# Pacing of the GpSimd indirect gathers of selected key rows: completion waits replaced by short scratch writes between gathers

A Trainium2 kernel in raw Bass, reviewed for correctness before it was run.

## The reference

~~~python
import numpy as np
import jax
import jax.numpy as jnp
def _softmax(x, axis=-1):
    return jax.nn.softmax(x, axis=axis)
def _gelu(x):
    return jax.nn.gelu(x, approximate=True)
def _silu(x):
    return jax.nn.silu(x)
def _sigmoid(x):
    return jax.nn.sigmoid(x)
def _layernorm(x, axis=-1, eps=1e-05):
    m = jnp.mean(x, axis=axis, keepdims=True)
    v = jnp.var(x, axis=axis, keepdims=True)
    return (x - m) / jnp.sqrt(v + eps)
def _scatter_add(tgt, idx, src, axis=0):
    return tgt.at[idx].add(src)
def _segment_sum(src, seg, n):
    return jax.ops.segment_sum(src, seg, n)
kernel_name = 'mk_seq_postln_d2_jaxref_r8_0f54eb'
def setup_inputs(seed: int=0):
    np.random.seed(seed)
    _w = jnp.asarray
    def _L0_attn_setup():
        import jax, jax.numpy as jnp
        import numpy as np
        B, L = (2, 128)
        D_MODEL, D_CKV, D_CQ = (128, 32, 64)
        N_HEAD, D_HEAD, D_ROPE = (8, 64, 32)
        N_IDX_HEAD = 4
        K_TS, LW = (96, 64)
        ROPE_BASE = 10000.0
        def _pope(x, angles):
            cos, sin = (jnp.cos(angles), jnp.sin(angles))
            mu1, mu2 = jnp.split(jax.nn.softplus(x), 2, axis=-1)
            return jnp.concatenate([mu1 * cos - mu2 * sin, mu1 * sin + mu2 * cos], axis=-1)
        def _forward(x, W_dkv, W_uk, W_uv, W_dq, W_uq, W_qr, W_kr, W_out, idx_wq, idx_wk, idx_w, raw_delta):
            B_, L_, _ = x.shape
            c_kv = x @ W_dkv
            q_i = (x @ idx_wq).reshape(B_, L_, N_IDX_HEAD, D_HEAD)
            k_i = x @ idx_wk
            s_i = jax.nn.relu(jnp.einsum('bthd,bsd->bths', q_i, k_i))
            I = jnp.einsum('bths,h->bts', s_i, idx_w)
            qpos = jnp.arange(L_)[:, None]
            kpos = jnp.arange(L_)[None, :]
            local = (kpos >= qpos - LW + 1) & (kpos <= qpos)
            causal = kpos > qpos
            I = jnp.where(local[None], jnp.inf, I)
            I = jnp.where(causal[None], -jnp.inf, I)
            kk = min(K_TS, L_)
            _, idx = jax.lax.top_k(I, kk)
            bi = jnp.arange(B_)[:, None, None]
            key_c = (c_kv @ W_uk)[bi, idx].reshape(B_, L_, kk, N_HEAD, D_HEAD)
            value = (c_kv @ W_uv)[bi, idx].reshape(B_, L_, kk, N_HEAD, D_HEAD)
            c_q = x @ W_dq
            query_c = (c_q @ W_uq).reshape(B_, L_, N_HEAD, D_HEAD)
            half = D_ROPE // 2
            theta = 1.0 / ROPE_BASE ** (2.0 * jnp.arange(half, dtype=jnp.float32) / D_ROPE)
            delta = -2.0 * jnp.pi * jax.nn.sigmoid(raw_delta)
            angles_q = jnp.arange(L_, dtype=jnp.float32)[:, None] * theta[None, :] + delta
            query_r = _pope((c_q @ W_qr).reshape(B_, L_, N_HEAD, D_ROPE), angles_q[None, :, None, :])
            kr_sel = (x @ W_kr)[bi, idx]
            angles_k = jnp.arange(kk, dtype=jnp.float32)[:, None] * theta[None, :] + delta
            key_r = _pope(kr_sel, angles_k[None, None, :, :])
            scale = (D_HEAD + D_ROPE) ** (-0.5)
            q_c = query_c.transpose(0, 2, 1, 3)
            q_r = query_r.transpose(0, 2, 1, 3)
            k_c = key_c.transpose(0, 3, 1, 2, 4)
            v = value.transpose(0, 3, 1, 2, 4)
            scores = (jnp.einsum('bhld,bhlkd->bhlk', q_c, k_c) + jnp.einsum('bhld,blkd->bhlk', q_r, key_r)) * scale
            attn = jax.nn.softmax(scores.astype(jnp.float32), axis=-1).astype(v.dtype)
            out = jnp.einsum('bhlk,bhlkd->bhld', attn, v)
            out = out.transpose(0, 2, 1, 3).reshape(B_, L_, N_HEAD * D_HEAD)
            return out @ W_out
        key = jax.random.key(seed)
        ks = jax.random.split(key, 14)
        def w(k, shape, fan_in):
            return jax.random.normal(k, shape, dtype=jnp.float32) * fan_in ** (-0.5)
        return {'x': jax.random.normal(ks[0], (B, L, D_MODEL), dtype=jnp.float32), 'W_dkv': w(ks[1], (D_MODEL, D_CKV), D_MODEL), 'W_uk': w(ks[2], (D_CKV, N_HEAD * D_HEAD), D_CKV), 'W_uv': w(ks[3], (D_CKV, N_HEAD * D_HEAD), D_CKV), 'W_dq': w(ks[4], (D_MODEL, D_CQ), D_MODEL), 'W_uq': w(ks[5], (D_CQ, N_HEAD * D_HEAD), D_CQ), 'W_qr': w(ks[6], (D_CQ, N_HEAD * D_ROPE), D_CQ), 'W_kr': w(ks[7], (D_MODEL, D_ROPE), D_MODEL), 'W_out': w(ks[8], (N_HEAD * D_HEAD, D_MODEL), N_HEAD * D_HEAD), 'idx_wq': w(ks[9], (D_MODEL, N_IDX_HEAD * D_HEAD), D_MODEL), 'idx_wk': w(ks[10], (D_MODEL, D_HEAD), D_MODEL), 'idx_w': jnp.ones((N_IDX_HEAD,), dtype=jnp.float32), 'raw_delta': jax.random.normal(ks[11], (D_ROPE // 2,), dtype=jnp.float32) * 0.1}
    _L0_attn_in = _L0_attn_setup()
    def _L0_ffn_setup():
        import math
        import jax, jax.numpy as jnp
        import numpy as np
        CAPACITY_FACTOR = 1.25
        key = jax.random.key(seed)
        ks = jax.random.split(key, 5)
        B, S, H, F, E = (4, 512, 128, 128, 32)
        scale_in = 1.0 / math.sqrt(H)
        scale_mid = 1.0 / math.sqrt(F)
        return {'x': jax.random.normal(ks[0], (B, S, H), dtype=jnp.float32), 'w_router': jax.random.normal(ks[1], (H, E), dtype=jnp.float32) * scale_in, 'w_gate': jax.random.normal(ks[2], (E, H, F), dtype=jnp.float32) * scale_in, 'w_up': jax.random.normal(ks[3], (E, H, F), dtype=jnp.float32) * scale_in, 'w_down': jax.random.normal(ks[4], (E, F, H), dtype=jnp.float32) * scale_mid}
    _L0_ffn_in = _L0_ffn_setup()
    def _L1_attn_setup():
        import jax, jax.numpy as jnp
        import numpy as np
        SHIFTS = (-32, -16, -4, -1, 1, 4, 16, 32)
        LN_EPS = 1e-05
        key = jax.random.key(seed)
        k_x, k_g, k_v, k_gm, k_bt = jax.random.split(key, 5)
        B, L, D = (4, 512, 128)
        n = len(SHIFTS) + 1
        scale = 1.0 / np.sqrt(D)
        x = jax.random.normal(k_x, (B, L, D), dtype=jnp.float32)
        gate_W = jax.random.normal(k_g, (n * D, D), dtype=jnp.float32) * scale
        value_W = jax.random.normal(k_v, (D, D), dtype=jnp.float32) * scale
        gamma = jnp.ones((D,), dtype=jnp.float32)
        beta = jnp.zeros((D,), dtype=jnp.float32)
        return {'x': x, 'gate_W': gate_W, 'value_W': value_W, 'gamma': gamma, 'beta': beta}
    _L1_attn_in = _L1_attn_setup()
    def _L1_ffn_setup():
        import jax, jax.numpy as jnp
        import numpy as np
        B, T, D = (2, 256, 128)
        E, K, H = (8, 2, 88)
        SH = 88 * 2
        EPS = 1e-20
        STD = 0.02
        key = jax.random.key(seed)
        ks = jax.random.split(key, 8)
        return {'x': jax.random.normal(ks[0], (B, T, D), jnp.float32), 'Wg': jax.random.normal(ks[1], (E, D), jnp.float32) * STD, 'W1': jax.random.normal(ks[2], (E, D, H), jnp.float32) * STD, 'W3': jax.random.normal(ks[3], (E, D, H), jnp.float32) * STD, 'W2': jax.random.normal(ks[4], (E, H, D), jnp.float32) * STD, 'Ws1': jax.random.normal(ks[5], (D, SH), jnp.float32) * STD, 'Ws3': jax.random.normal(ks[6], (D, SH), jnp.float32) * STD, 'Ws2': jax.random.normal(ks[7], (SH, D), jnp.float32) * STD}
    _L1_ffn_in = _L1_ffn_setup()
    _d = {'L0_attn_x': _L0_attn_in['x'], 'L0_attn_W_dkv': _L0_attn_in['W_dkv'], 'L0_attn_W_uk': _L0_attn_in['W_uk'], 'L0_attn_W_uv': _L0_attn_in['W_uv'], 'L0_attn_W_dq': _L0_attn_in['W_dq'], 'L0_attn_W_uq': _L0_attn_in['W_uq'], 'L0_attn_W_qr': _L0_attn_in['W_qr'], 'L0_attn_W_kr': _L0_attn_in['W_kr'], 'L0_attn_W_out': _L0_attn_in['W_out'], 'L0_attn_idx_wq': _L0_attn_in['idx_wq'], 'L0_attn_idx_wk': _L0_attn_in['idx_wk'], 'L0_attn_idx_w': _L0_attn_in['idx_w'], 'L0_attn_raw_delta': _L0_attn_in['raw_delta'], 'L0_ffn_w_router': _L0_ffn_in['w_router'], 'L0_ffn_w_gate': _L0_ffn_in['w_gate'], 'L0_ffn_w_up': _L0_ffn_in['w_up'], 'L0_ffn_w_down': _L0_ffn_in['w_down'], 'L1_attn_gate_W': _L1_attn_in['gate_W'], 'L1_attn_value_W': _L1_attn_in['value_W'], 'L1_attn_gamma': _L1_attn_in['gamma'], 'L1_attn_beta': _L1_attn_in['beta'], 'L1_ffn_Wg': _L1_ffn_in['Wg'], 'L1_ffn_W1': _L1_ffn_in['W1'], 'L1_ffn_W3': _L1_ffn_in['W3'], 'L1_ffn_W2': _L1_ffn_in['W2'], 'L1_ffn_Ws1': _L1_ffn_in['Ws1'], 'L1_ffn_Ws3': _L1_ffn_in['Ws3'], 'L1_ffn_Ws2': _L1_ffn_in['Ws2']}
    _x0 = _d['L0_attn_x']
    _d['L0_attn_x'] = jax.random.normal(jax.random.fold_in(jax.random.key(seed), 1), (1, 2048, 128), dtype=_x0.dtype)
    del _x0
    return _d
def reference(L0_attn_x, L0_attn_W_dkv, L0_attn_W_uk, L0_attn_W_uv, L0_attn_W_dq, L0_attn_W_uq, L0_attn_W_qr, L0_attn_W_kr, L0_attn_W_out, L0_attn_idx_wq, L0_attn_idx_wk, L0_attn_idx_w, L0_attn_raw_delta, L0_ffn_w_router, L0_ffn_w_gate, L0_ffn_w_up, L0_ffn_w_down, L1_attn_gate_W, L1_attn_value_W, L1_attn_gamma, L1_attn_beta, L1_ffn_Wg, L1_ffn_W1, L1_ffn_W3, L1_ffn_W2, L1_ffn_Ws1, L1_ffn_Ws3, L1_ffn_Ws2):
    def _L0_attn_ref(x, W_dkv, W_uk, W_uv, W_dq, W_uq, W_qr, W_kr, W_out, idx_wq, idx_wk, idx_w, raw_delta):
        import jax, jax.numpy as jnp
        import numpy as np
        B, L = (2, 128)
        D_MODEL, D_CKV, D_CQ = (128, 32, 64)
        N_HEAD, D_HEAD, D_ROPE = (8, 64, 32)
        N_IDX_HEAD = 4
        K_TS, LW = (96, 64)
        ROPE_BASE = 10000.0
        def _pope(x, angles):
            cos, sin = (jnp.cos(angles), jnp.sin(angles))
            mu1, mu2 = jnp.split(jax.nn.softplus(x), 2, axis=-1)
            return jnp.concatenate([mu1 * cos - mu2 * sin, mu1 * sin + mu2 * cos], axis=-1)
        def _forward(x, W_dkv, W_uk, W_uv, W_dq, W_uq, W_qr, W_kr, W_out, idx_wq, idx_wk, idx_w, raw_delta):
            B_, L_, _ = x.shape
            c_kv = x @ W_dkv
            q_i = (x @ idx_wq).reshape(B_, L_, N_IDX_HEAD, D_HEAD)
            k_i = x @ idx_wk
            s_i = jax.nn.relu(jnp.einsum('bthd,bsd->bths', q_i, k_i))
            I = jnp.einsum('bths,h->bts', s_i, idx_w)
            qpos = jnp.arange(L_)[:, None]
            kpos = jnp.arange(L_)[None, :]
            local = (kpos >= qpos - LW + 1) & (kpos <= qpos)
            causal = kpos > qpos
            I = jnp.where(local[None], jnp.inf, I)
            I = jnp.where(causal[None], -jnp.inf, I)
            kk = min(K_TS, L_)
            _, idx = jax.lax.top_k(I, kk)
            bi = jnp.arange(B_)[:, None, None]
            key_c = (c_kv @ W_uk)[bi, idx].reshape(B_, L_, kk, N_HEAD, D_HEAD)
            value = (c_kv @ W_uv)[bi, idx].reshape(B_, L_, kk, N_HEAD, D_HEAD)
            c_q = x @ W_dq
            query_c = (c_q @ W_uq).reshape(B_, L_, N_HEAD, D_HEAD)
            half = D_ROPE // 2
            theta = 1.0 / ROPE_BASE ** (2.0 * jnp.arange(half, dtype=jnp.float32) / D_ROPE)
            delta = -2.0 * jnp.pi * jax.nn.sigmoid(raw_delta)
            angles_q = jnp.arange(L_, dtype=jnp.float32)[:, None] * theta[None, :] + delta
            query_r = _pope((c_q @ W_qr).reshape(B_, L_, N_HEAD, D_ROPE), angles_q[None, :, None, :])
            kr_sel = (x @ W_kr)[bi, idx]
            angles_k = jnp.arange(kk, dtype=jnp.float32)[:, None] * theta[None, :] + delta
            key_r = _pope(kr_sel, angles_k[None, None, :, :])
            scale = (D_HEAD + D_ROPE) ** (-0.5)
            q_c = query_c.transpose(0, 2, 1, 3)
            q_r = query_r.transpose(0, 2, 1, 3)
            k_c = key_c.transpose(0, 3, 1, 2, 4)
            v = value.transpose(0, 3, 1, 2, 4)
            scores = (jnp.einsum('bhld,bhlkd->bhlk', q_c, k_c) + jnp.einsum('bhld,blkd->bhlk', q_r, key_r)) * scale
            attn = jax.nn.softmax(scores.astype(jnp.float32), axis=-1).astype(v.dtype)
            out = jnp.einsum('bhlk,bhlkd->bhld', attn, v)
            out = out.transpose(0, 2, 1, 3).reshape(B_, L_, N_HEAD * D_HEAD)
            return out @ W_out
        return _forward(x, W_dkv, W_uk, W_uv, W_dq, W_uq, W_qr, W_kr, W_out, idx_wq, idx_wk, idx_w, raw_delta)
    def _L0_ffn_ref(x, w_router, w_gate, w_up, w_down):
        import math
        import jax, jax.numpy as jnp
        import numpy as np
        CAPACITY_FACTOR = 1.25
        B, S, H = x.shape
        E = w_gate.shape[0]
        T = B * S
        C = int(math.ceil(CAPACITY_FACTOR * T / E))
        xt = x.reshape(T, H)
        logits = xt @ w_router
        probs = jax.nn.softmax(logits, axis=-1)
        top1 = jnp.argmax(probs, axis=-1)
        gate = jnp.take_along_axis(probs, top1[:, None], axis=1)[:, 0]
        onehot = jax.nn.one_hot(top1, E, dtype=jnp.int32)
        pos = jnp.cumsum(onehot, axis=0)[jnp.arange(T), top1] - 1
        accepted = pos < C
        slot = jnp.where(accepted, top1 * C + pos, E * C)
        buf = jnp.zeros((E * C + 1, H), dtype=x.dtype).at[slot].set(xt)
        buf = buf[:E * C].reshape(E, C, H)
        g = jnp.einsum('ech,ehf->ecf', buf, w_gate)
        u = jnp.einsum('ech,ehf->ecf', buf, w_up)
        y = jnp.einsum('ecf,efh->ech', jax.nn.silu(g) * u, w_down)
        out_tok = y.reshape(E * C, H)[jnp.clip(slot, 0, E * C - 1)]
        out_tok = jnp.where(accepted[:, None], out_tok * gate[:, None], 0.0)
        return (xt + out_tok).reshape(B, S, H)
    def _L1_attn_ref(x, gate_W, value_W, gamma, beta):
        import jax, jax.numpy as jnp
        import numpy as np
        SHIFTS = (-32, -16, -4, -1, 1, 4, 16, 32)
        LN_EPS = 1e-05
        B, L, D = x.shape
        n = len(SHIFTS) + 1
        v = jnp.einsum('bld,ed->ble', x, value_W)
        stacked = jnp.stack([v] + [jnp.roll(v, -s, axis=1) for s in SHIFTS], axis=2)
        gates = jax.nn.sigmoid(jnp.einsum('bld,ed->ble', x, gate_W))
        gates = gates.reshape(B, L, n, D)
        out = jnp.sum(stacked * gates, axis=2)
        mu = jnp.mean(out, axis=-1, keepdims=True)
        var = jnp.mean(jnp.square(out - mu), axis=-1, keepdims=True)
        return (out - mu) * jax.lax.rsqrt(var + LN_EPS) * gamma + beta
    def _L1_ffn_ref(x, Wg, W1, W3, W2, Ws1, Ws3, Ws2):
        import jax, jax.numpy as jnp
        import numpy as np
        B, T, D = (2, 256, 128)
        E, K, H = (8, 2, 88)
        SH = 88 * 2
        EPS = 1e-20
        STD = 0.02
        b, t, d = x.shape
        n = b * t
        xf = x.reshape(n, d)
        gates = jax.nn.softmax(xf @ Wg.T, axis=-1)
        top_v, top_i = jax.lax.top_k(gates, K)
        masked = jnp.zeros_like(gates).at[jnp.arange(n)[:, None], top_i].set(top_v)
        masked = masked / (masked.sum(-1, keepdims=True) + EPS)
        h = jnp.einsum('nd,edh->enh', xf, W1)
        g = jnp.einsum('nd,edh->enh', xf, W3)
        y = jnp.einsum('enh,ehd->end', jax.nn.silu(h) * g, W2)
        routed = jnp.einsum('ne,end->nd', masked, y)
        shared = jax.nn.silu(xf @ Ws1) * (xf @ Ws3) @ Ws2
        return (routed + shared).reshape(b, t, d)
    x = L0_attn_x
    x = _layernorm(x + _L0_attn_ref(x, L0_attn_W_dkv, L0_attn_W_uk, L0_attn_W_uv, L0_attn_W_dq, L0_attn_W_uq, L0_attn_W_qr, L0_attn_W_kr, L0_attn_W_out, L0_attn_idx_wq, L0_attn_idx_wk, L0_attn_idx_w, L0_attn_raw_delta), axis=-1)
    x = _layernorm(x + _L0_ffn_ref(x, L0_ffn_w_router, L0_ffn_w_gate, L0_ffn_w_up, L0_ffn_w_down), axis=-1)
    x = _layernorm(x + _L1_attn_ref(x, L1_attn_gate_W, L1_attn_value_W, L1_attn_gamma, L1_attn_beta), axis=-1)
    x = _layernorm(x + _L1_ffn_ref(x, L1_ffn_Wg, L1_ffn_W1, L1_ffn_W3, L1_ffn_W2, L1_ffn_Ws1, L1_ffn_Ws3, L1_ffn_Ws2), axis=-1)
    return x
_drawn_inputs = setup_inputs
def setup_inputs(seed=0):
    import zlib
    import numpy as np
    out = dict(_drawn_inputs(seed))
    spreads = {'L0_attn_idx_w': (1.0, 0.2), 'L1_attn_gamma': (1.0, 0.2), 'L1_attn_beta': (0.0, 0.1)}
    factors = {'L0_attn_raw_delta': 8.0,
     'L1_ffn_Wg': 8.0,
     'L1_ffn_W1': 8.0,
     'L1_ffn_W3': 8.0,
     'L1_ffn_W2': 8.0,
     'L1_ffn_Ws1': 8.0,
     'L1_ffn_Ws3': 8.0,
     'L1_ffn_Ws2': 8.0}
    for name, (base, spread) in spreads.items():
        noise = np.random.default_rng([zlib.crc32(name.encode()), seed]).standard_normal(out[name].shape)
        drawn = base * np.exp(spread * noise) if base else spread * noise
        out[name] = jnp.asarray(drawn.astype(out[name].dtype))
    for name, factor in factors.items():
        out[name] = (out[name] * factor).astype(out[name].dtype)
    return out
~~~

## The kernel before

This version passed the check below.

Parts that the change does not touch are left out, as marked.

~~~python
from contextlib import ExitStack
import numpy as np
import concourse.bass as bass
from concourse import mybir
F32 = mybir.dt.float32
BF16 = mybir.dt.bfloat16
F16 = mybir.dt.float16
U32 = mybir.dt.uint32
ALU = mybir.AluOpType
ACT = mybir.ActivationFunctionType
P = 128
L = 2048
D = 128
NT = L // P
CKV, CQ = 32, 64
NH, DH, DR = 8, 64, 32
HALF = DR // 2
NIH = 4
KTS, LW = 96, 64
NSEL = KTS - LW
SCALE = (DH + DR) ** -0.5
ROPE_BASE = 10000.0
QB = 16
NB = P // QB
GPB = 4
NG = NB * GPB
WIN = QB + LW
NS = P + WIN
PAD = LW
BIG = 1.0e30
LOW = -3.0e38
E0, C0 = 32, 80
NSLOT = E0 * C0
EG = 4
NEG = E0 // EG
NXB = 4
NEW = 5
ONE_HOT = (1, 2, 3, 4)
KTM = max(ONE_HOT, default=0) + 1
KW = 3 * DR
GW = GPB * KW
RING_G, RING_X, RING_W = 21, 3, 4
RING = RING_G + RING_X + RING_W
NVS, NOH = 7, 6
LAG_S, LAG_M, LAG_E, LAG_R, LAG_N, LAG_T, LAG_W = 1, 2, 3, 4, 5, 6, 7
LAG_SCATTER = 6
FIXED = LW // QB
WARM_TILE, WARM_K, WARM_P, WARM_T = 10, 2, 1, 0
SHIFTS = (0, -32, -16, -4, -1, 1, 4, 16, 32)
NGATE = len(SHIFTS)
ROLL = 32
E1, H1 = 8, 88
HID = (E1 + 2) * H1
NHB = -(-HID // P)
HLAST = HID - P * (NHB - 1)
BLOCKS = (NHB - 1,) + tuple(range(NHB - 1))
WR = 32
CH = 512
NCH = L // CH
TPC = CH // P
LN_EPS = 1e-5
SUM_EPS = 1e-20
def keys_of(t):
    return P if t == 0 else P * t + LW
def chunks_of(t):
    return -(-keys_of(t) // CH)
def ring_order(n):
    return sum(1 for m in range(n) if m // NB not in ONE_HOT)
def gathered(o):
    return 64 * (o // RING + (1 if o % RING >= FIXED else 0))
def hot_order(n):
    return sum(1 for m in range(n) if m // NB in ONE_HOT)
def key_tiles(n):
    t, b = divmod(n, NB)
    return -(-(P * t + QB * (b + 1) - LW) // P)
def hot_tiles(n):
    return sum(key_tiles(m) for m in range(n) if m // NB in ONE_HOT)
def chunk_base(t):
    return sum(chunks_of(u) for u in range(t))
N0, N1 = -2 * NB, NT * NB + 2 * NB + 3
STAGES = {"add": (1, 0, 1), "norm_scale": (2, 0, 1), "normalize": (3, 0, 1), "x1_t": (5, 1, 2), "x1_copy": (6, 1, 2),
          "router": (7, 1, 2), "route": (8, 1, 2), "gate_exp": (9, 1, 2), "cumulate": (9, 1, 2), "count": (10, 1, 2),
          "place": (10, 0, 2)}
WARM_TAIL = {1: 3, 2: 3, 3: 3, 4: 3, 5: 3, 6: 3, 8: 2, 9: 2, 10: 1, 12: 1, 14: 2, 15: 1}
def stage_step(stage, t):
    step, last_but_one, last = STAGES[stage]
    return NB * (t + 2) + step - (last if t == NT - 1 else last_but_one if t == NT - 2 else 0)
TILE_AT = {stage: {stage_step(stage, t): t for t in range(NT)} for stage in STAGES}
INDEX_END = NB * (NT - 2) - -1
START_ROOM = 1.1
TOP_STEPS = 12
def index_plan():
    items = [("sum", 1, c) for c in range(chunks_of(1))]
    for t in range(1, NT):
        nxt = chunks_of(t + 1) if t + 1 < NT else 0
        at = [TOP_STEPS if t == 1 else (c + 1) * TOP_STEPS // (nxt + 1) for c in range(nxt)]
        for k in range(TOP_STEPS):
            items.append(("top", t, k))
            items += [("sum", t + 1, c) for c in range(nxt) if at[c] == k + 1]
    def cost(item):
        kind, t, i = item
        if kind == "sum":
            return 3 * 1.16 * min(CH, keys_of(t) - CH * i) / 1000 + 0.2
        return (1.04 * keys_of(t) / 1000 + 0.07) if i < TOP_STEPS - 1 else 0.1
    other = (0.0, 0.9, 1.9, 1.3, 0.0, 0.6, 0.0, 0.8)
    def hot(n):
        return 0.25 * key_tiles(n) + 0.2 if n // NB in ONE_HOT else 0.0
    def lay(level):
        plan, done_at, top_end, n, left = {}, {0: N0}, {0: N0}, N0 + 2, 0.0
        for item in items:
            m = chunk_base(item[1]) + item[2]
            first = N0
            if item[0] == "sum":
                first = done_at[m - 1] + 2 if n >= -6 else done_at[m - 2] + 2 if m >= 2 else N0
            if item[0] == "sum" and item[2] == 0 and item[1] >= 2:
                first = max(first, top_end[item[1] - 2] + 3)
            while left <= 0 or n < first:
                n += 1
                if n < 0:
                    left = min(left, 0.0) + START_ROOM
                else:
                    left = min(left, 0.0) + max(0.0, level - (0.7 if n >= 3 else 0.0) - other[n % NB] - hot(n))
            plan.setdefault(n, []).append(item)
            if item[0] == "sum":
                done_at[m] = n
            else:
                top_end[item[1]] = n
            left -= cost(item)
        return plan, done_at, n
    level = 2.0
    while lay(level)[2] > INDEX_END:
        level += 0.02
    plan, done_at, _ = lay(level)
    pairs = {}
    for t in range(2, NT):
        for c in range(chunks_of(t)):
            m = chunk_base(t) + c
            last = done_at[m] - 2
            first = max(last - 1, done_at[m - 2] if m >= 2 else N0, done_at[m - 1] - 2 if m >= 1 else N0)
            for u, n in ((0, first), (1, last)):
                pairs.setdefault(n, []).append((t, 2 * c + u))
    for t in range(1, NT):
        ready = max(n for n, its in plan.items() if ("top", t, TOP_STEPS - 1) in its)
        assert ready < NB * (t - 1) + 6 or t <= 2
    return pairs, plan
C_ID = 0
C_MASK = C_ID + P
C_MASK0 = C_MASK + NS
C_IM = C_MASK0 + NS
C_IM0 = C_IM + P
C_TRI = C_IM0 + P
C_IOTA = C_TRI + P
C_RC = C_IOTA + E0
C_RS = C_RC + HALF
C_ONES = C_RS + HALF
C_EPS = C_ONES + P
C_KEY = C_EPS + 1
C_N = C_KEY + KTM
def shape_constants():
    c = np.zeros((P, C_N), np.float32)
    c[:, C_ID:C_ID + P] = np.eye(P)
    row = np.arange(P)
    ql = row // NH
    col = np.arange(P)
    sel = (ql[:, None] % GPB) == (col[None, :] // NSEL)
    w = np.arange(WIN)
    local = (w[None, :] >= ql[:, None] + 1) & (w[None, :] <= ql[:, None] + LW)
    first = np.broadcast_to(w[None, :] < LW, (P, WIN))
    for base, loc in ((C_MASK, local), (C_MASK0, first)):
        c[:, base:base + P] = np.where(sel, 0, BIG)
        c[:, base + P:base + NS] = np.where(loc, 0, BIG)
    qi = 4 * (row % 32) + row // 32
    c[:, C_IM:C_IM + P] = np.where(col[None, :] <= qi[:, None], 0, -BIG)
    b = np.maximum(qi - (LW - 1), 0)[:, None]
    c[:, C_IM0:C_IM0 + P] = np.where(col[None, :] < b, 0, np.where(col[None, :] < b + LW, LOW, -BIG))
    c[:, C_TRI:C_TRI + P] = row[:, None] <= row[None, :]
    c[:, C_IOTA:C_IOTA + E0] = np.arange(E0)
    theta = (np.float32(1.0) / np.float32(ROPE_BASE) ** (np.float32(2.0) * np.arange(HALF, dtype=np.float32)
                                                        / np.float32(DR))).astype(np.float32)
    rank = ((LW + row % NSEL).astype(np.float32)[:, None] * theta[None, :]).astype(np.float64)
    c[:, C_RC:C_RC + HALF] = np.cos(rank)
    c[:, C_RS:C_RS + HALF] = np.sin(rank)
    c[:, C_ONES:C_ONES + P] = 1.0
    c[:, C_EPS] = LN_EPS
    c[:, C_KEY:C_KEY + KTM] = row[:, None] + P * np.arange(KTM)[None, :]
    q = np.arange(L)
    tq = (q.astype(np.float32)[:, None] * theta[None, :]).astype(np.float64)
    tk = q[:, None] * theta[None, :].astype(np.float64)
    tl = tq + np.maximum(q - (LW - 1), 0)[:, None] * theta[None, :].astype(np.float64)
    tab = np.stack([np.cos(tq), np.sin(tq), np.cos(tl), np.sin(tl), np.cos(tk), np.sin(tk)], 1)
    tab = tab.reshape(NT, P, 6, HALF).transpose(1, 2, 0, 3)
    return c, np.ascontiguousarray(tab.reshape(P, 6 * NT * HALF)).astype(np.float32)
def program(nc, dram, out):
    with ExitStack() as ctx:
        def sb(name, shape, dt=F32):
            return ctx.enter_context(nc.sbuf_tensor(name, shape, dt))
        def sem(name):
            return ctx.enter_context(nc.semaphore(name))
        key_rows_h = nc.dram_tensor("key_rows", (L, DR + CKV), F32, kind="Internal")
        key_rows = key_rows_h.ap()
        val_rows_h = nc.dram_tensor("val_rows", (PAD + L, CKV), F32, kind="Internal")
        val_rows = val_rows_h.ap()
        idx_rows = nc.dram_tensor("idx_rows", (max(len(ONE_HOT), 1), P, NSEL), F16, kind="Internal").ap()
        xslots = nc.dram_tensor("xslots", (NSLOT, D), F32, kind="Internal").ap()
        yslots = nc.dram_tensor("yslots", (NSLOT, D), F32, kind="Internal").ap()
        cst = sb("cst", [P, C_N])
        ident = cst[:, C_ID:C_ID + P]
        ones = cst[:, C_ONES:C_ONES + P]
        tab = sb("tab", [P, 6, NT, HALF])
        rot = sb("rot", [P, 6, NT, HALF])
        rtmp = sb("rtmp", [P, 2, NT, HALF])
        rank_tab = sb("rank_tab", [P, 2, 2, HALF])
        raw = sb("raw", [P, HALF + 1])
        dlt = sb("dlt", [P, 8, HALF + 1])
        xT = sb("xT", [P, L])
        xr = sb("xr", [P, NT, D])
        w_idxq = sb("w_idxq", [P, 2 * P])
        w_idxk = sb("w_idxk", [P, P])
        w_kv = sb("w_kv", [P, DR + CKV])
        w_dq = sb("w_dq", [P, CQ])
        w_first = sb("w_first", [P, NH * (CQ + 2 * CKV + D)])
        w_uqT, w_ukT, w_uvT, w_out = (
            w_first[0:DH, NH * a:NH * (a + n)].rearrange("p (h n) -> p h n", h=NH)
            for a, n in ((0, CQ), (CQ, CKV), (CQ + CKV, CKV), (CQ + 2 * CKV, D)))
        w_q = sb("w_q", [CQ, 2 * NH * DR])
        w_vo = sb("w_vo", [2 * CKV, NH // 2, D])
        w_i = sb("w_i", [P, NIH])
        w_router = sb("w_router", [P, E0])
        kiT = sb("kiT", [P, L])
        qiT = sb("qiT", [P, 2, L])
        cq_region = sb("cq_region", [P, L])
        cqT = cq_region[0:CQ, :]
        klocT = sb("klocT", [P, PAD + L])
        kmu = sb("kmu", [P, NT, DR])
        G = sb("G", [P, 2 * NG * P])
        ring = [G[:, GW * i:GW * (i + 1)].rearrange("p (j n) -> p j n", j=GPB) for i in range(RING_G)]
        ring += [xT[:, GW * i:GW * (i + 1)].rearrange("p (j n) -> p j n", j=GPB) for i in range(RING_X)]
        ring += [w_first[:, GW * i:GW * (i + 1)].rearrange("p (j n) -> p j n", j=GPB) for i in range(RING_W)]
        at = 2 * NG * P - NT * (DR + CKV) - NT * P
        grow = G[:, at:at + NT * (DR + CKV)].rearrange("p (t n) -> p t n", t=NT)
        lrow = G[:, at + NT * (DR + CKV):].rearrange("p (t n) -> p t n", t=NT)
        ring_clear = at // GW
        vs = [xT[:, GW * RING_X + P * i:GW * RING_X + P * (i + 1)].rearrange("p (j n) -> p j n", j=GPB)
              for i in range(NVS)]
        idxf = sb("idxf", [P, NSEL], U32)
        idx = sb("idx", [P, NT, NG], U32)
        R = sb("R", [P, 2, NIH, CH])
        SC = sb("SC", [P, 2, L])
        top = sb("top", [P, 4, 8])
        QF = sb("QF", [P, NH, P])
        qe = sb("qe", [P, NH, 2, HALF])
        qmu = sb("qmu", [P, NH, 2, HALF])
        qt = sb("qt", [P, 4, NH * 2, HALF])
        Q = sb("Q", [P, 2, P, NH])
        KT = sb("KT", [P, 2, GPB, P])
        S = sb("S", [P, 2, NS])
        PR = sb("PR", [P, 4, 2 * P])
        PT = sb("PT", [P, 2, 2 * P])
        V = sb("V", [WIN, 2, NB, CKV])
        ot_region = sb("ot_region", [P, 2 * NB * QB * NH])
        OT = ot_region[0:2 * CKV, 0:NH * P].rearrange("p (a h b q) -> p a h b q", a=2, h=NH // 2, b=NB)
        nmin = sb("nmin", [P, 2])
        psumr = sb("psumr", [P, 4])
        rinv = sb("rinv", [P, 2])
        xa = sb("xa", [P, D])
        stats = sb("stats", [P, TPC, 6])
        mv = sb("mv", [P, TPC, 2])
        lnv = sb("lnv", [P, 2, TPC])
        x1 = sb("x1", [P, 4, D])
        x1T = sb("x1T", [P, P])
        r8 = sb("r8", [P, 8])
        r8i = sb("r8i", [P, 8], U32)
        rex = sb("rex", [P, E0])
        rlog = sb("rlog", [P, E0])
        rsm = sb("rsm", [P, 8])
        onehot = sb("onehot", [P, E0])
        ohsum = sb("ohsum", [P, E0])
        rjunk = sb("rjunk", [P, E0])
        gm = sb("gm", [P, NT])
        slot_in = sb("slot_in", [P, NT], U32)
        slot_out = sb("slot_out", [P, NT], U32)
        zrow = sb("zrow", [P, 5 * P])
        one_hot = [tab[:, :, :, :].rearrange("p a t f -> p (a t f)")[:, CH // 2 * i:CH // 2 * (i + 1)].bitcast(BF16)
                   for i in range(NOH)]
        idx_all = [rtmp[:, i, :, :].rearrange("p t f -> p (t f)").bitcast(F16) for i in range(2)]
        parts = KTM * KW // 2
        kmu_flat = kmu[:, :, :].rearrange("p t f -> p (t f)")
        key_part = [v.bitcast(BF16).rearrange("p (t n) -> p t n", t=KTM) for v in
                    (kmu_flat[:, 0:parts], kmu_flat[:, parts:2 * parts], zrow[:, 0:parts])]
        rank_t = zrow[:, parts:parts + NSEL]
        key_rest = zrow[:, parts + NSEL:parts + NSEL + KTM * (DR + CKV)].rearrange("p (t n) -> p t n", t=KTM)
        idx_half = [zrow[:, 5 * P - NSEL // 2 * (i + 1):5 * P - NSEL // 2 * i].bitcast(F16)
                    for i in range(len(ONE_HOT))]
        w_value = kiT[:, 0:D]
        w_gates = kiT[:, D:D * (1 + NGATE)]
        EW = 3 * EG * D
        w_ex = [region[:, EW * i:EW * (i + 1)].rearrange("p (w e n) -> p w e n", w=3, e=EG)
                for region, i in ((qiT[:, :, :].rearrange("p a n -> p (a n)"), 0),
                                  (qiT[:, :, :].rearrange("p a n -> p (a n)"), 1),
                                  (R[:, :, :, :].rearrange("p a h n -> p (a h n)"), 0),
                                  (R[:, :, :, :].rearrange("p a h n -> p (a h n)"), 1),
                                  (tab[:, :, :, :].rearrange("p a t f -> p (a t f)"), 0))]
        w_up = xT[:, 0:2 * HID].rearrange("p (a n) -> p a n", a=2)
        w_down = cq_region[:, 0:NHB * D].rearrange("p (e n) -> p e n", e=NHB)
        gamma = cq_region[:, NHB * D:(NHB + 1) * D]
        beta = cq_region[:, (NHB + 1) * D:(NHB + 2) * D]
        w_g8 = cq_region[:, (NHB + 2) * D:(NHB + 2) * D + E1]
        at = (NHB + 2) * D + E1
        spread_f = cq_region[0:WR, at:at + (NHB - 1) * P // 2]
        ident_f = cq_region[:, at + (NHB - 1) * P // 2:at + (NHB - 1) * P // 2 + P // 2]
        psK = ctx.enter_context(nc.psum_tensor("psK", [P, CH], F32))
        psX = ctx.enter_context(nc.psum_tensor("psX", [P, CH], F32))
        psS = [ctx.enter_context(nc.psum_tensor(f"psS{i}", [P, CH], F32)) for i in range(2)]
        psP = ctx.enter_context(nc.psum_tensor("psP", [P, CH], F32))
        psI = [ctx.enter_context(nc.psum_tensor(f"psI{i}", [P, CH], F32)) for i in range(2)]
        psM = ctx.enter_context(nc.psum_tensor("psM", [P, CH], F32))
        PX = psX[:, 0:P]
        PY = psS[1][:, 3 * P:4 * P]
        names = """ld_cst ld_tab ld_x ld_x2 ld_w ld_raw ld_late zeroed zslots kv_mm
            w_mm w_cp kproj kproj_cp rope_p lat_row key_l mu lrot kr_out val_out g_rot lT lT_cp rope rope_a
            i_mm i_relu i_first comb im topk idx_ready q_mm q_e q_chain qf_a q_t q_cp
            k_t k_ev s_mm s_min p_exp p_t p_cp pv orec p_nrm o_cp v_ld
            y_mm bn ln_a x1_n x1d x1_t x1_cp lg_mm lg_e rt_a rt cum_mm lg_cp rte plc slots_ready ld_l1
# ... lines 324 to 326 left out
        s_sct = [sem(f"s_sct{i}") for i in range(4)]
        s_g = [sem(f"s_g{i}") for i in range(RING)]
        s_ib = [sem(f"s_ib{i}") for i in range(2)]
        index_pairs, index_steps = index_plan()
# ... lines 331 to 351 left out
        CHUNKS = L // CH
# ... lines 353 to 355 left out
        again += [(s["v_ld"], 16 * (NT + 4)), (s["ix_w"], 64 * len(ONE_HOT)), (s["ld_w"], 16 * 7), (s["ld_x2"], 16)]
        again += [(s_g[i], 64 * len(range(i + RING, len(ring_block), RING))) for i in range(FIXED)]
        again += [(s["ld_raw"], 16), (s["ld_tab"], 16)]
        flat = G[:, :]
# ... lines 360 to 384 left out
        with nc.Block() as block:
            @block.sync
            def _(sp):
# ... lines 388 to 399 left out
                sp.dma_start(w_uqT[:, :, :], dram["W_uqT"]).then_inc(s["ld_late"], 16)
                sp.dma_start(w_ukT[:, :, :], dram["W_ukT"]).then_inc(s["ld_late"], 16)
                sp.dma_start(w_uvT[:, :, :], dram["W_uvT"]).then_inc(s["ld_late"], 16)
                sp.dma_start(w_out[:, :, :], dram["W_out"]).then_inc(s["ld_late"], 16)
                sp.dma_start(w_q[:, NH * CKV:], dram["W_qr"]).then_inc(s["ld_late"], 16)
                sp.dma_start(w_router[:, :], dram["w_router"]).then_inc(s["ld_late"], 16)
                sp.dma_start(xr[:, :, :], dram["x"]).then_inc(s["ld_late"], 16)
                sp.wait_ge(s["zeroed"], 1)
                sp.dma_start(val_rows[0:PAD, :], zrow[0:PAD, 0:CKV]).then_inc(s["val_out"], 16)
                for i in range(4):
                    n = NSLOT // 4
                    sp.dma_start(xslots[n * i:n * (i + 1), :].rearrange("(p r) d -> p (r d)", p=P),
                                 zrow[:, :]).then_inc(s["zslots"], 16)
                sp.wait_ge(s["mu"], 5)
                sp.wait_ge(s["zeroed"], 5)
                sp.wait_ge(s["lat_row"], 4)
                sp.dma_start(key_rows.rearrange("(t p) d -> p t d", p=P), grow).then_inc(s["kr_out"], 16)
                sp.dma_start(val_rows[PAD:, :].rearrange("(t p) d -> p t d", p=P),
                             grow[:, :, DR:]).then_inc(s["val_out"], 16)
                sp.wait_ge(s["kr_out"], 16)
                same = bass.AP(key_rows_h, LW * (DR + CKV), [[DR + CKV, NSEL], [0, FIXED * GPB], [1, DR + CKV]])
                for a in range(GPB):
                    to = G[NSEL * a:NSEL * (a + 1), 0:FIXED * GW].rearrange("r (k n) -> r k n", n=KW)
                    sp.dma_start(to[:, :, DR:], same).then_inc(s["kr_out"], 16)
                sp.wait_ge(s["val_out"], 32)
                def load_indices(t, b):
                    n = NB * t + b
                    m = hot_order(n)
                    if m >= 2:
                        sp.wait_ge(s["oh"], hot_tiles(n - 1 if b >= 1 else NB * ONE_HOT[m // NB - 1] + NB - 1))
                    else:
                        sp.wait_ge(s["lrot"], 2)
                    sp.wait_ge(s["ix_w"], 64 * (m // NB + 1))
                    row = idx_rows[m // NB, QB * b:QB * (b + 1), :].rearrange("q r -> (q r)")
                    sp.dma_start(idx_all[m % 2], row.partition_broadcast(P)).then_inc(s_ib[m % 2], 16)
                for t in range(NT):
                    if t in ONE_HOT:
                        for b in range(2):
                            load_indices(t, b)
                    if t >= 2:
                        sp.wait_ge(s["pv"], NB * (t - 1))
                    if t == 0:
                        for b in range(4):
                            sp.dma_start(V[:, 0, b, :], val_rows[PAD:PAD + WIN, :]).then_inc(s["v_ld"], 16)
                        src = bass.AP(val_rows_h, 4 * QB * CKV, [[CKV, WIN], [QB * CKV, NB - 4], [1, CKV]])
                        sp.dma_start(V[:, 0, 4:, :], src).then_inc(s["v_ld"], 16)
                    else:
                        src = bass.AP(val_rows_h, P * t * CKV, [[CKV, WIN], [QB * CKV, NB], [1, CKV]])
                        sp.wait_ge(s["v_ld"], 16 * (4 + t))
                        sp.dma_start(V[:, t % 2, :, :], src).then_inc(s["v_ld"], 16)
                    if t in ONE_HOT:
                        for b in range(2, NB):
                            load_indices(t, b)
                    if t + 1 in ONE_HOT:
                        o = ONE_HOT.index(t + 1)
                        sp.wait_ge(s["idx_ready"], t + 2)
                        to = idx_rows[o].rearrange("(g a) r -> a g r", a=GPB)
                        for a in range(GPB):
                            sp.dma_start(to[a], idx_half[o][32 * a:32 * a + 32, :]).then_inc(s["ix_w"], 16)
                sp.wait_ge(s["oh_mm"], hot_tiles(NT * NB))
                sp.wait_ge(s["i_relu"], 4 * chunk_base(NT))
                sp.wait_ge(s["comb"], 3 * chunk_base(NT))
                sp.dma_start(w_value, dram["value_W"]).then_inc(s["ld_l1"], 16)
                sp.dma_start(w_gates, dram["gate_W"]).then_inc(s["ld_l1"], 16)
                for k in range(NEW):
                    load_experts(sp, k)
                sp.wait_ge(s["q_mm"], NT)
                sp.dma_start(w_down, dram["W_hid2"]).then_inc(s["ld_l1"], 16)
                sp.dma_start(gamma, dram["gamma"]).then_inc(s["ld_l1"], 16)
                sp.dma_start(beta, dram["beta"]).then_inc(s["ld_l1"], 16)
                sp.dma_start(w_g8, dram["Wg"]).then_inc(s["ld_l1"], 16)
                sp.dma_start(spread_f, dram["spread"]).then_inc(s["ld_l1"], 16)
                sp.dma_start(ident_f, dram["ident16"]).then_inc(s["ld_l1"], 16)
                sp.wait_ge(s["pv"], NB * NT)
                sp.dma_start(w_up[:, 0, :], dram["W_hid1"]).then_inc(s["ld_l1"], 16)
                sp.dma_start(w_up[:, 1, :], dram["W_hid3"]).then_inc(s["ld_l1"], 16)
                second_sync(sp)
            @block.gpsimd
            def _(pool):
                pool.memset(zrow[:, :], 0.0).then_inc(s["zeroed"], 1)
                pool.memset(ohsum[:, :], 0.0).then_inc(s["zeroed"], 1)
                pool.memset(klocT[:, 0:PAD], 0.0).then_inc(s["zeroed"], 1)
                pool.memset(PR[:, :, NS:], 0.0).then_inc(s["zeroed"], 1)
                pool.memset(lrow[:, :, 0:2 * DR], 0.0).then_inc(s["zeroed"], 1)
                done = [0]
                def link(ins):
                    done[0] += 1
                    ins.then_inc(s["rope_p"], 1)
                    pool.wait_ge(s["rope_p"], done[0])
                pool.wait_ge(s["rope"], 6)
                pool.wait_ge(s["ld_tab"], 16)
                rotary_angles(pool, link, QF[:, 0:4, :].rearrange("p a (b f) -> p (a b) f", f=HALF).rearrange(
                    "p (a t) f -> p a t f", a=2), (2, 0))
                pool.wait_ge(s["kr_out"], 16)
                for t in range(NT):
                    if t not in ONE_HOT:
                        pool.wait_ge(s["idx_ready"], t + 1)
                        for g in range(FIXED * GPB if t == 0 else 0, NG):
                            o = ring_order(NB * t + g // GPB)
                            if g % GPB == 0 and o == ring_clear:
                                pool.wait_ge(s["lT"], NT)
                                pool.wait_ge(s["val_out"], 32)
                                pool.wait_ge(s["kb"], 7)
                            if g % GPB == 0 and o == RING_G:
                                pool.wait_ge(s["kproj"], 4 * CHUNKS)
                                pool.wait_ge(s["kv_mm"], 2)
                            if g % GPB == 0 and o == RING - RING_W:
                                pool.wait_ge(s["w_cp"], 3)
                            if g % GPB == 0 and o >= RING:
                                pool.wait_ge(s["pv"], ring_block[o - RING] + 1)
                            if g % GPB == 1 and o > FIXED:
                                pool.wait_ge(s_g[(o - 1) % RING], gathered(o - 1))
                            pool.indirect_dma_start(
                                ring[o % RING][:, g % GPB, DR:], None, key_rows,
                                bass.IndirectOffsetOnAxis(ap=idx[:, t, g:g + 1], axis=0),
                            ).then_inc(s_g[o % RING], 16)
                    if t == LAG_SCATTER:
                        pool.wait_ge(s["zslots"], 64)
                    if t >= LAG_SCATTER:
                        scatter(pool, t - LAG_SCATTER)
                for t in range(NT - LAG_SCATTER, NT):
                    scatter(pool, t)
                second_gpsimd(pool)
            @block.tensor
            def _(pe):
                warm_w = cst[:, C_TRI:C_TRI + P // 2].bitcast(BF16)
                warm_x = cst[:, C_TRI:C_TRI + P].bitcast(BF16)[:, None, :].to_broadcast([P, 2, 2 * P])
                def keep_warm(ps, count):
                    for _ in range(count):
                        pe.matmul(ps[:, :].rearrange("p (a n) -> p a n", a=2), warm_w, warm_x, start=True, stop=True,
                                  skip_group_check=True)
                def index_pair(t, u):
                    c, pair = u // 2, u % 2
                    w = min(CH, keys_of(t) - CH * c)
                    m = 2 * chunk_base(t) + u
                    if m == 0:
                        pe.wait_ge(s["kproj_cp"], 4)
                    else:
                        pe.wait_ge(s["i_relu"], 2 * m)
                    for i in range(2):
                        lhs = qiT[64 * i:64 * i + 64, pair, P * t:P * (t + 1)]
                        pe.matmul(psI[i][:, 0:w], lhs, kiT[64 * i:64 * i + 64, CH * c:CH * c + w],
                                  start=True, stop=True).then_inc(s["i_mm"], 1)
                pe.wait_ge(s["ld_w"], 16 * 7)
                pe.wait_ge(s["ld_x"], 16)
                def project(c):
                    for i, (lhs, rows) in enumerate(((w_idxk[:, :], P), (w_idxq[:, 0:P], P), (w_idxq[:, P:2 * P], P),
                                                     (w_dq[:, :], CQ))):
                        n = 4 * c + i
                        if n >= 4:
                            pe.wait_ge(s["kproj_cp"], n - 3)
                        pe.matmul(proj_banks(c)[i][0:rows, :], lhs, xT[:, CH * c:CH * (c + 1)],
                                  start=True, stop=True).then_inc(s["kproj"], 1)
                project(0)
                pe.wait_ge(s["ld_x2"], 16)
                for h in range(2):
                    for i in range(8):
                        t = 8 * h + i
                        mm = pe.matmul([psS[0], psM][h][:, 64 * i:64 * i + 64], xT[:, P * t:P * (t + 1)], w_kv[:, :],
                                       start=True, stop=True, skip_group_check=True)
                    mm.then_inc(s["kv_mm"], 1)
                for t in range(2):
                    for u in range(2):
                        index_pair(t, u)
                for c in range(1, CHUNKS):
                    project(c)
                pe.wait_ge(s["kproj_cp"], 4 * CHUNKS)
                pe.wait_ge(s["ld_late"], 16 * 7)
                for h in range(NH):
                    mm = pe.matmul(psP[0:CQ, CKV * h:CKV * (h + 1)], w_uqT[:, h, :], w_ukT[:, h, :],
                                   start=True, stop=True, skip_group_check=True)
                mm.then_inc(s["w_mm"], 1)
                for j in range(2):
                    pe.wait_ge(s["w_cp"], 1 + j)
                    for h in range(4):
                        at = CKV * (h % 2)
                        mm = pe.matmul(psP[at:at + CKV, D * (h // 2):D * (h // 2 + 1)], w_uvT[:, 4 * j + h, :],
                                       w_out[:, 4 * j + h, :], start=True, stop=True, skip_group_check=True)
                    mm.then_inc(s["w_mm"], 1)
                def q_project(t):
                    if t == 0:
                        pe.wait_ge(s["w_cp"], 3)
                        pe.wait_ge(s["kproj_cp"], 4 * CHUNKS)
                        pe.wait_ge(s["lat_row"], 4)
                        pe.wait_ge(s["mu"], 4)
                    if t >= 1:
                        pe.wait_ge(s["q_cp"], 2 * t)
                    pe.matmul(psM[:, :], cqT[:, P * t:P * (t + 1)], w_q[:, :], start=True,
                              stop=True).then_inc(s["q_mm"], 1)
                def q_transpose(t, j):
                    if j == 0:
                        pe.wait_ge(s["q_chain"], 10 * (t + 1))
                        pe.wait_ge(s["qf_a"], 3 * (t + 1))
                    else:
                        pe.wait_ge(s["q_cp"], 2 * t + 1)
                    for h in range(4):
                        mm = pe.transpose(psM[:, P * h:P * (h + 1)], QF[:, 4 * j + h, :], ident)
                    mm.then_inc(s["q_t"], 1)
                def front(n):
                    t, b = divmod(n, NB)
                    if t in ONE_HOT:
                        front_one_hot(n)
                        return
                    if n >= 1:
                        pe.wait_ge(s["k_ev"], n)
                    else:
                        pe.wait_ge(s["lT_cp"], NT // 4)
                    keep_warm(psK, WARM_TILE if b == 2 else WARM_K)
                    pe.wait_ge(s["g_rot"], ring_order(n) + 1)
                    for j in range(GPB):
                        mm = pe.transpose(psK[0:KW, P * j:P * (j + 1)], ring[ring_order(n) % RING][:, j, :], ident)
                    mm.then_inc(s["k_t"], 1)
                def front_one_hot(n):
                    kts = key_tiles(n)
                    pe.wait_ge(s["k_ev"], n)
                    pe.wait_ge(s["kb"], 7)
                    for kt in range(kts):
                        o = hot_tiles(n) + kt
                        pe.wait_ge(s["oh"], o + 1)
                        for part in range(3):
                            mm = pe.matmul(psK[0:KW, :], key_part[part][:, kt, :], one_hot[o % NOH],
                                           start=(kt == 0 and part == 0), stop=(kt == kts - 1 and part == 2),
# ... lines 622 to 666 left out
                def weighted(n):
# ... lines 668 to 677 left out
                    for j in range(GPB):
                        rows = vs[hot_order(n) % NVS][:, j, :] if t in ONE_HOT \
                            else ring[ring_order(n) % RING][:, j, 2 * DR:]
                        mm = pe.matmul(o[:, 32 * j:32 * j + 32], rows,
                                       PT[:, n % 2, 32 * j:32 * j + 32], start=False, stop=(j == GPB - 1),
# ... lines 683 to 935 left out
            def _(dve):
# ... lines 937 to 1059 left out
                def g_rotate(n):
# ... lines 1061 to 1063 left out
                    o = ring_order(n)
                    if o < FIXED:
                        dve.wait_ge(s["kr_out"], 16 + 16 * GPB)
                    else:
                        dve.wait_ge(s_g[o % RING], gathered(o))
                    slot = ring[o % RING]
                    mu = slot[:, :, None, DR:2 * DR].to_broadcast([P, GPB, 2, DR])
                    rank = rank_tab[:, :, :, :].rearrange("p a k f -> p a (k f)")[:, None, :, :]
# ... lines 1072 to 1215 left out
def second_part(nc, dram, out, ctx, sem, m, k):
# ... lines 1217 to 1221 left out
    GC = EG * C0
# ... lines 1223 to 1241 left out
    def sb(name, shape, dt=F32):
        return ctx.enter_context(nc.sbuf_tensor(name, shape, dt))
# ... lines 1244 to 1863 left out
def kernel(**inputs):
# ... lines 1865 to 1888 left out
    arrays = {
        "cst": consts,
        "tab": tables,
        "raw": np.concatenate([np.tile(raw, (P, 1)), np.tile(raw, P // HALF)[:, None]], 1),
# ... lines 1893 to 1896 left out
        "idx_w": np.tile(a("L0_attn_idx_w"), (P, 1)),
# ... lines 1898 to 1911 left out
        "gamma": np.tile(a("L1_attn_gamma"), (P, 1)),
        "beta": np.tile(a("L1_attn_beta"), (P, 1)),
# ... lines 1914 to 1922 left out
    dram = {n: nc.dram_tensor(f"in_{n}", v.shape, F32, kind="ExternalInput").ap() for n, v in arrays.items()}
    out = nc.dram_tensor("out_0", (L, D), F32, kind="ExternalOutput").ap()
# ... lines 1925 to 1928 left out
~~~

## The change

The GpSimd queue issues four indirect gathers per 16-query block into a 28-slot ring. It used to stop at the second gather of each block until the previous block's gathers had landed. The new version drops that stop and puts a short memset of a private scratch tile, `spacer`, before the second, third and fourth gather of each block. Gathers then go out at a steady rate without paying the DMA completion latency. Slot reuse is still governed by the `pv` wait, and the consumer still waits on each slot's own semaphore.

~~~diff
--- before.py
+++ after.py
@@ -43,8 +43,9 @@
 RING = RING_G + RING_X + RING_W
 NVS, NOH = 7, 6
 LAG_S, LAG_M, LAG_E, LAG_R, LAG_N, LAG_T, LAG_W = 1, 2, 3, 4, 5, 6, 7
 LAG_SCATTER = 6
+SPACE = 160
 FIXED = LW // QB
 WARM_TILE, WARM_K, WARM_P, WARM_T = 10, 2, 1, 0
 SHIFTS = (0, -32, -16, -4, -1, 1, 4, 16, 32)
 NGATE = len(SHIFTS)
@@ -209,8 +210,9 @@
         tab = sb("tab", [P, 6, NT, HALF])
         rot = sb("rot", [P, 6, NT, HALF])
         rtmp = sb("rtmp", [P, 2, NT, HALF])
         rank_tab = sb("rank_tab", [P, 2, 2, HALF])
+        spacer = sb("spacer", [P, SPACE])
         raw = sb("raw", [P, HALF + 1])
         dlt = sb("dlt", [P, 8, HALF + 1])
         xT = sb("xT", [P, L])
         xr = sb("xr", [P, NT, D])
@@ -506,10 +508,10 @@
                             if g % GPB == 0 and o == RING - RING_W:
                                 pool.wait_ge(s["w_cp"], 3)
                             if g % GPB == 0 and o >= RING:
                                 pool.wait_ge(s["pv"], ring_block[o - RING] + 1)
-                            if g % GPB == 1 and o > FIXED:
-                                pool.wait_ge(s_g[(o - 1) % RING], gathered(o - 1))
+                            if g % GPB:
+                                pool.memset(spacer[:, :], 0.0)
                             pool.indirect_dma_start(
                                 ring[o % RING][:, g % GPB, DR:], None, key_rows,
                                 bass.IndirectOffsetOnAxis(ap=idx[:, t, g:g + 1], axis=0),
                             ).then_inc(s_g[o % RING], 16)
~~~

## The check

The check is the build for the chip, then a run in the instruction-level simulator with its race detector on. The run must end, and the outputs must be finite and agree with the reference within bounds. The ways it can end:

A. it passes
B. a data race: two accesses to the same memory (SBUF, PSUM or DRAM) that nothing orders, a PSUM bank conflict among them
C. a semaphore race: a wait that different increments can meet, or an increment or clear that is not ordered with a wait and can change what the wait sees
D. deadlock or hang: instructions wait on each other for ever, whether the build finds the cycle, the simulator stops, or the run times out
E. NaN or inf turns up in an output or on the way
F. wrong values: finite, but they differ from the reference by more than the check allows
G. a read of memory that was never written or still holds another tile's data, or an access out of bounds
H. the build refuses the kernel: no space, an operand or instruction that the hardware rules do not allow, or a check of the builder such as low-precision accumulation
I. the chip stops the program with an error

## The review, before the run

**What the removed wait protected.** `pool.wait_ge(s_g[(o - 1) % RING], gathered(o - 1))` told GpSimd only that the previous block's gathers had landed. Three things could have relied on that.

- *Ring slots.* A slot is rewritten only after `pool.wait_ge(s["pv"], ring_block[o - RING] + 1)`. That is downstream of the DVE's `dve.wait_ge(s_g[o % RING], gathered(o))` for the old contents, so the old gather has landed and been consumed. First uses are guarded by `o == ring_clear` (5120 // 384 = 13), `o == RING_G` (21) and `o == RING - RING_W` (24). These sit on `g % GPB == 0` and are unchanged.
- *Index columns.* `idx[:, t, g:g + 1]` has its own column for every tile and gather, and `idx_ready` comes first. The visible code does not reuse a column.
- *`key_rows`.* It is written once, and GpSimd waits for `kr_out` before the loop.

**Semaphore counts.** Twelve tiles are outside `ONE_HOT`, so there are 96 ring blocks. Six of them are fixed. Each other block adds 4 × 16 = 64 to its slot's semaphore, and the DVE waits for multiples of 64. The next 64 on that semaphore come 28 blocks later, behind `pv`, so no partial sum from a later block can meet an earlier wait. For slots 0 to 5 the gathers are at o = 28+i, 56+i and 84+i, which is 192 in total. This matches the `again` entry. One waiter has gone and no increment has moved.

**Later reuse of the `s_g` semaphores.** GpSimd's own last ring wait covers only block 95 − 28 = 67. `scatter` for the last tiles should depend on attention output, hence on every DVE gather wait, but its body is not shown. The old code did not wait for block 95 on GpSimd either, so the final ordering already came from elsewhere.

**Deadlock.** A wait is removed and none is added. The memsets depend on nothing.

**Gathers in flight.** The old bound was about five gathers. The new bound is the ring, 28 × 4 = 112. A 128-row gather is about 8 data descriptors plus one completion per engine, so the worst case is about 1008 per engine. The Trainium skill's "Debugging Trainium Hangs" lists overflow of the 16 KiB-per-partition Pool carveout as a cause of hangs. At 16 bytes each that is 1024 descriptors per partition. If each engine's ring has one partition, it just fits. `idx_ready` and the issue rate should keep the real number lower.

**`spacer` itself.** GpSimd writes it and nothing reads it, so there is no cross-engine hazard and no uninitialised read. Successive memsets write the same bytes with no semaphore between them. The Trainium skill's "GPSIMD Engine Reference" gives each core a fixed 16 partitions and warns about reading what another core wrote. Here the same core rewrites its own partitions, with the same zero. The open point is whether the race detector wants same-engine write-after-write ordered. On TensorE, `keep_warm` overwrites one bank repeatedly without waits, so that engine at least is accepted. GpSimd's visible dependent chain uses `link`, which settles nothing about pure overwrites.

**Space.** The `sb` tensors of `program` come to about 52,251 words, or 209,004 bytes per partition. The Trainium skill's "SBUF — State Buffer" gives about 208 KiB usable, which is 212,992 bytes. That leaves about 3,988 bytes before `spacer` takes 640, so about 3,350 remain for the hidden `sb` calls of `second_part` and for padding. The first part packs small items into `zrow` (`idx_half[3]` even overlaps `key_rest`), which suggests memory is tight.

**Numerics, shapes, dtypes.** No arithmetic changes. `[P, 160]` fp32 in SBUF is a legal GpSimd memset. The added tensor shifts later addresses by 640 bytes, a multiple of 32.

**Least trust.** The unsynchronised `pool.memset(spacer[:, :], 0.0)` under the race detector, then the SBUF budget.

Chances: A 0.64, B 0.14, C 0.03, D 0.04, E 0.01, F 0.01, G 0.01, H 0.10, I 0.02.

Forecast: A

## The result

The version failed with a data race.

~~~text
RaceCondition: Single-core race (core 0)
WRITE(spacer) without proper synchronization with prior op WRITE(spacer) which is Pool instruction #24, but this WRITE is only synchronized with Pool instructions through #22.
Prior Instruction I-362 :  PL Memset out=[dt.float32@spacer_set:[[160, 128], [1, 160]]] mode=Const constant=0 
Current Instruction I-366 :  PL Memset out=[dt.float32@spacer_set:[[160, 128], [1, 160]]] mode=Const constant=0 
~~~

## The repair

A later version passed the same check. Against the failing version:

~~~diff
--- before.py
+++ after.py
@@ -38,19 +38,19 @@
 ONE_HOT = (1, 2, 3, 4)
 KTM = max(ONE_HOT, default=0) + 1
 KW = 3 * DR
 GW = GPB * KW
 RING_G, RING_X, RING_W = 21, 3, 4
 RING = RING_G + RING_X + RING_W
 NVS, NOH = 7, 6
 LAG_S, LAG_M, LAG_E, LAG_R, LAG_N, LAG_T, LAG_W = 1, 2, 3, 4, 5, 6, 7
 LAG_SCATTER = 6
-SPACE = 160
+SPACE = 64
 FIXED = LW // QB
 WARM_TILE, WARM_K, WARM_P, WARM_T = 10, 2, 1, 0
 SHIFTS = (0, -32, -16, -4, -1, 1, 4, 16, 32)
 NGATE = len(SHIFTS)
 ROLL = 32
 E1, H1 = 8, 88
 HID = (E1 + 2) * H1
 NHB = -(-HID // P)
 HLAST = HID - P * (NHB - 1)
@@ -504,19 +504,19 @@
                                 pool.wait_ge(s["kb"], 7)
                             if g % GPB == 0 and o == RING_G:
                                 pool.wait_ge(s["kproj"], 4 * CHUNKS)
                                 pool.wait_ge(s["kv_mm"], 2)
                             if g % GPB == 0 and o == RING - RING_W:
                                 pool.wait_ge(s["w_cp"], 3)
                             if g % GPB == 0 and o >= RING:
                                 pool.wait_ge(s["pv"], ring_block[o - RING] + 1)
                             if g % GPB:
-                                pool.memset(spacer[:, :], 0.0)
+                                link(pool.memset(spacer[:, :], 0.0))
                             pool.indirect_dma_start(
                                 ring[o % RING][:, g % GPB, DR:], None, key_rows,
                                 bass.IndirectOffsetOnAxis(ap=idx[:, t, g:g + 1], axis=0),
                             ).then_inc(s_g[o % RING], 16)
                     if t == LAG_SCATTER:
                         pool.wait_ge(s["zslots"], 64)
                     if t >= LAG_SCATTER:
                         scatter(pool, t - LAG_SCATTER)
                 for t in range(NT - LAG_SCATTER, NT):
~~~

## Which parts matter

Each of these was run through the same check:

- only the part of the repair at lines 47 to 47 (from `SPACE = 160`) of the failing version: failed with a data race, as before
- only the part of the repair at lines 513 to 513 (from `pool.memset(spacer[:, :], 0.0)`) of the failing version: passed the check

## Why

**The fault.** The change added this line to the gather loop on GpSimd:

`if g % GPB:` / `pool.memset(spacer[:, :], 0.0)`

`GPB` is 4, so three of every four gathers are preceded by a memset of the whole of `spacer`. All of these memsets write the same `[P, SPACE]` bytes. None has a `then_inc`, and nothing on GpSimd waits for one before the next is issued.

The first two in code order can be counted. `FIXED` is `LW // QB` = 64 // 16 = 4, so tile 0 starts at `g = FIXED * GPB = 16`, which gives no memset. `g = 17` writes `spacer`, and `g = 18` writes it again. At this block `o` is 4, so none of the `g % GPB == 0` waits and no `pv` wait stands between the two. The gather between them increments `s_g`, but its completion says nothing about the memset, and the change had also removed GpSimd's wait on `s_g`.

**The message.** The tool reports a WRITE to `spacer` against a prior WRITE to `spacer`, both Pool memsets with 160 elements per partition. The prior write is Pool instruction #24, and the later one is ordered only after Pool instructions through #22. The only same-engine ordering visible on this queue is `link`, which increments `rope_p` and waits for it. It was last used in `rotary_angles`, before the loop. That fits a horizon stopping just short of the first memset. The body of `rotary_angles` is left out, so #22 and #24 cannot be counted out exactly. Program order on the Pool queue did not count as ordering for the detector.

**The repair.** The line that matters is `link(pool.memset(spacer[:, :], 0.0))`. It adds one to `rope_p` when the memset completes and makes GpSimd wait for the running total `done[0]`. Every memset is then complete before the next gather is issued, and therefore before the next memset. Twelve tiles use the ring: 96 blocks, less 4 fixed ones, times 3 gives 276 linked memsets. The counter in `done` simply continues from the rotary chain.

The separate runs decide the rest. With only the `link` line, and `SPACE` still 160, the kernel passes. With only `SPACE = 64`, it fails with the same race. The size therefore has nothing to do with the fault; it only shortens each memset.

**Cure or silence.** The `link` genuinely orders the writes; it does not hide them from the checker. What it orders was harmless in value, because every write stores 0.0 and no visible line reads `spacer`. A side effect is that each paced gather now really waits for its memset to finish.

**What else the runs show.** The link-only run also passed without the old `s_g` wait on GpSimd. Dropping that wait was therefore not a fault in this check, and a 160-word `spacer` fits in SBUF.

**Not settled.** Two things were not run: giving each memset its own bytes, and whether repeated overwrites on engines other than GpSimd and TensorE get the same treatment. The evidence also does not show whether the pacing gains any time.

## On a chip

Probably no harm from the racing writes: every one stores the same zeros in `spacer`, and no visible code reads it. The Trainium skill's "GPSIMD Engine Reference" also has each Q7 core serve its own fixed 16 partitions, and its warning concerns reading partitions that a different core wrote. This rests on that page and the code; no chip run is shown. Whether the larger number of gathers in flight fits the Pool queue's descriptor space on a chip is a separate question that these runs do not settle.

## The review in hindsight

The review found the exact place and named it least trusted, but gave B only 0.14 and forecast A. The sentence that seems to have been given too much weight is: "On TensorE, `keep_warm` overwrites one bank repeatedly without waits, so that engine at least is accepted." The next sentence set aside the GpSimd evidence: `link` "settles nothing about pure overwrites".

Both sentences are true as written. The low figure for B nevertheless let leniency on another engine, and the equal values, outweigh what the code hinted. The code leaned the other way without proving it. GpSimd's own helper increments a semaphore and waits after each linked instruction, which suggests that queue order was not trusted there for dependent instructions. The five unlinked setup memsets each write different bytes, so the visible part of the passing version held no precedent for an unordered overwrite on GpSimd.

The review was right that no visible code reads `spacer`. It miscounted the fixed blocks: `FIXED` is 64 // 16 = 4, not 6, so the `again` entry of 192 covers slots 0 to 3, and slots 4 and 5 also take a gather at `o` = 4 and 5. Its argument does not depend on that number. Its conclusions on slot reuse, semaphore counts and deadlock, and its estimate that the space would fit, agree with the link-only run, which passed with `SPACE` at 160 and the old gather wait gone.

## What to carry to other kernels

When a change adds a repeated instruction with a fixed scratch output on an engine other than TensorE, treat each repetition as a write-after-write on that scratch and look for the semaphore wait or explicit drain that orders it. Here the race detector did not accept GpSimd queue order as that ordering, even though the bytes were equal and no visible line read them. Shrinking the scratch tile did not help; a completion increment and a wait after each write did. Look at how an engine's own passing code orders its instructions before leaning on what another engine is allowed.
